# A change to a kernel

A Trainium2 kernel in raw Bass. Each change is traced through the code before it is run; then its result is given, and at the end why.

## The inputs

From the reference program:

~~~python
kernel_name = 'mk_decoder_postln_d4_seqx_r8_1f97e3'
~~~

The reference program's inputs, by name, type and shape:

~~~text
x: float32 [2, 512, 128]
ctx_1024: float32 [2, 154, 128]
itok_BxS2_0_2047: int32 [2, 154]
itok_BxS_0_511: int32 [2, 512]
mask_BxS2_bk0: bool [2, 154]
L0_attn_x_r: float32 [1, 1, 128]
L0_attn_x_w: float32 [1, 1, 128]
L0_attn_x_k: float32 [1, 1, 128]
L0_attn_x_v: float32 [1, 1, 128]
L0_attn_x_a: float32 [1, 1, 128]
L0_attn_x_g: float32 [1, 1, 128]
L0_attn_w0: float32 [1, 1, 128]
L0_attn_w1: float32 [128, 64]
L0_attn_w2: float32 [64, 128]
L0_attn_a0: float32 [1, 1, 128]
L0_attn_a1: float32 [128, 64]
L0_attn_a2: float32 [64, 128]
L0_attn_v0: float32 [1, 1, 128]
L0_attn_v1: float32 [128, 32]
L0_attn_v2: float32 [32, 128]
L0_attn_g1: float32 [128, 128]
L0_attn_g2: float32 [128, 128]
L0_attn_k_k: float32 [1, 1, 128]
L0_attn_k_a: float32 [1, 1, 128]
L0_attn_r_k: float32 [2, 64]
L0_attn_Wr: float32 [128, 128]
L0_attn_Wk: float32 [128, 128]
L0_attn_Wv: float32 [128, 128]
L0_attn_Wo: float32 [128, 128]
L0_attn_ln_w: float32 [128]
L0_attn_ln_b: float32 [128]
L0_xattn_ln_x_g: float32 [128]
L0_xattn_ln_x_b: float32 [128]
L0_xattn_ln_l_g: float32 [128]
L0_xattn_ln_l_b: float32 [128]
L0_xattn_q_gamma: float32 [64]
L0_xattn_k_gamma: float32 [64]
L0_xattn_W_q: float32 [128, 128]
L0_xattn_W_kv: float32 [128, 256]
L0_xattn_W_out: float32 [128, 128]
L0_xattn_b_out: float32 [128]
L0_ffn_router_w: float32 [32, 128]
L0_ffn_router_bias: float32 [32]
L0_ffn_gate_w: float32 [32, 128, 128]
L0_ffn_up_w: float32 [32, 128, 128]
L0_ffn_down_w: float32 [32, 128, 128]
L0_ffn_sgate_w: float32 [512, 128]
L0_ffn_sup_w: float32 [512, 128]
L0_ffn_sdown_w: float32 [128, 512]
L1_attn_w_Q: float32 [128, 128]
L1_attn_w_K: float32 [128, 128]
L1_attn_w_V: float32 [128, 128]
L1_xattn_Wq: float32 [128, 128]
L1_xattn_bq: float32 [128]
L1_xattn_Wk: float32 [128, 128]
L1_xattn_bk: float32 [128]
L1_xattn_Wv: float32 [128, 128]
L1_xattn_bv: float32 [128]
L1_xattn_Wo: float32 [128, 128]
L1_xattn_bo: float32 [128]
L1_ffn_Wqkv: float32 [6, 128, 3072]
L1_ffn_q_scale: float32 [6, 64]
L1_ffn_k_scale: float32 [6, 64]
L1_ffn_Wo: float32 [6, 1024, 128]
L1_ffn_ln_g: float32 [6, 128]
L1_ffn_ln_b: float32 [6, 128]
L1_ffn_W1: float32 [6, 128, 682]
L1_ffn_b1: float32 [6, 682]
L1_ffn_W2: float32 [6, 341, 128]
L1_ffn_b2: float32 [6, 128]
L2_attn_in_proj_weight: float32 [384, 128]
L2_attn_in_proj_bias: float32 [384]
L2_attn_out_w: float32 [128, 128]
L2_attn_out_b: float32 [128]
L2_attn_rel_pe: float32 [129, 8]
L2_xattn_Wq: float32 [128, 128]
L2_xattn_bq: float32 [128]
L2_xattn_Wk: float32 [128, 128]
L2_xattn_bk: float32 [128]
L2_xattn_Wv: float32 [128, 128]
L2_xattn_bv: float32 [128]
L2_xattn_Wo: float32 [128, 128]
L2_xattn_bo: float32 [128]
L2_ffn_W_experts: float32 [8, 128, 128]
L2_ffn_b_experts: float32 [8, 128]
L2_ffn_W_router: float32 [8, 128]
L2_ffn_b_router: float32 [8]
L3_attn_w_qkv: float32 [128, 3072]
L3_attn_w_gates: float32 [128, 16]
L3_attn_w_out: float32 [1024, 128]
L3_xattn_w_kv_comp: float32 [128, 32]
L3_xattn_w_q_down: float32 [128, 48]
L3_xattn_w_q_up: float32 [48, 1024]
L3_xattn_w_q_rope: float32 [48, 1024]
L3_xattn_w_k_up: float32 [32, 1024]
L3_xattn_w_k_rope: float32 [32, 64]
L3_xattn_w_v_up: float32 [32, 1024]
L3_xattn_w_out: float32 [1024, 128]
L3_ffn_proj: float32 [128, 16]
L3_ffn_C1: float32 [16, 64]
L3_ffn_Win1: float32 [129, 64]
L3_ffn_Wout1: float32 [512, 64]
L3_ffn_C2: float32 [16, 64]
L3_ffn_Win2: float32 [513, 64]
L3_ffn_Wout2: float32 [128, 64]
~~~

## The kernel

This version passes the check below. Parts that the changes do not touch are left out, as marked.

~~~python
from contextlib import ExitStack, contextmanager
import numpy as np
import concourse.bass as bass
from concourse import mybir
F32 = mybir.dt.float32
I32 = mybir.dt.int32
ALU = mybir.AluOpType
ACT = mybir.ActivationFunctionType
AX = mybir.AxisListType.X
P = 128
B = 2
S = 512
N = B * S
TILES = N // P
SK = 154
KT = 77
CT = B * SK
BIG = 3.0e37
BLK = 512
NB = N // BLK
LN_EPS = 1e-5
H16, D8 = 16, 8
D64 = 64
INNER = 1024
WC = INNER // P
DEPTH = 6
DI = 341
WIN = 32
REL = 64
EXT = 384
def shape_constants():
# ... lines 32 to 55 left out
    half = np.arange(0, D64, 2, dtype=np.float64)
# ... lines 57 to 87 left out
class Core:
# ... lines 89 to 92 left out
        self.const = {}
# ... lines 94 to 96 left out
    def buffer(self, mem, shape, name="work", dtype=F32):
        self.count += 1
        return mem.enter_context(self.nc.sbuf_tensor(f"{name}_{self.count}", list(shape), dtype))[:]
    def bank(self, i, n=1):
        return self.ps[:, i:i + n, :].rearrange("p b c -> p (b c)")
    @contextmanager
    def stage(self, *names):
# ... lines 104 to 111 left out
                def _(sp):
                    for tag, dst, src in orders:
                        sp.dma_start(dst, src).then_inc(self.fetched[tag][0], 16)
            if stale:
                @block.gpsimd
                def _(pool):
                    for s in stale:
                        pool.sem_clear(s)
# ... lines 120 to 129 left out
            def _(sp):
                for tag in tags:
                    sp.wait_ge(*self.fetched[tag])
# ... lines 133 to 145 left out
        def _(sp):
            for dst, src in pairs[0::2]:
                sp.dma_start(dst, src).then_inc(by_sync, 16)
            sp.wait_ge(by_sync, 16 * len(pairs[0::2]))
        if pairs[1::2]:
            @block.scalar
            def _(act):
                for dst, src in pairs[1::2]:
                    act.dma_start(dst, src).then_inc(by_act, 16)
                act.wait_ge(by_act, 16 * len(pairs[1::2]))
def products(core, jobs, ring=8):
# ... lines 157 to 167 left out
    with core.stage("product_done", "emptied_by_act", "emptied_by_dve") as (block, product_done, emptied_a, emptied_v):
# ... lines 169 to 180 left out
        def _(act):
            for j, (out, terms, func, scale, bias) in enumerate(jobs):
                if by_act[j]:
                    act.wait_ge(product_done, j + 1)
                    nc.scalar.activation(out, spot(j), func or ACT.Identity, scale=scale,
                                         bias=0.0 if bias is None else bias).then_inc(emptied_a, 1)
        @block.vector
        def _(dve):
            for j, (out, terms, func, scale, bias) in enumerate(jobs):
                if not by_act[j]:
                    dve.wait_ge(product_done, j + 1)
                    if bias is None:
                        ins = nc.vector.tensor_scalar(out, spot(j), scale, None, ALU.mult)
                    else:
                        ins = nc.vector.tensor_scalar(out, spot(j), scale, bias, ALU.mult, ALU.add)
                    ins.then_inc(emptied_v, 1)
def transposes(core, jobs, ring=8):
# ... lines 198 to 202 left out
    def whole(j):
        out, ins = jobs[j]
# ... lines 205 to 208 left out
    with core.stage("turned", "copied_by_act", "copied_by_dve") as (block, turned, copied_a, copied_v):
        @block.tensor
        def _(pe):
            for j, (out, ins) in enumerate(jobs):
                if j >= ring:
                    pe.wait_ge(copied_v if j % 2 else copied_a, (j - ring) // 2 + 1)
                for k, a in enumerate(ins):
                    mm = nc.tensor.transpose(spot(j, k), a, core.const["ident"][0:a.shape[0], 0:a.shape[0]])
                mm.then_inc(turned, 1)
        @block.scalar
        def _(act):
            for j in range(0, len(jobs), 2):
                act.wait_ge(turned, j + 1)
                nc.scalar.copy(jobs[j][0], whole(j)).then_inc(copied_a, 1)
        if len(jobs) > 1:
            @block.vector
            def _(dve):
                for j in range(1, len(jobs), 2):
                    dve.wait_ge(turned, j + 1)
                    nc.vector.tensor_copy(jobs[j][0], whole(j)).then_inc(copied_v, 1)
def normalise(core, src, dst, blocks, gain=None, shift=None, terms=None, bias=None, relu_eps=None):
    nc = core.nc
    eps = core.const["cols"][:, 0:1]
    with ExitStack() as mem:
        width = sum(b - a for a, b in blocks)
        centred = core.buffer(mem, [P, width])
        square = core.buffer(mem, [P, width])
        block, projected, summed, mean_done, centred_done, squared, var_done, rooted, dve_step, normed = \
            mem.enter_context(core.stage("projected", "residual_added", "mean_done", "centred", "squared", "var_done",
                                         "std_done", "dve_step", "normed"))
        def cols(t, k):
            a, b = blocks[k]
            return t[:, a:b]
        def own(t, k):
            a = blocks[0][0]
            return t[:, blocks[k][0] - a:blocks[k][1] - a]
        def bank(k, what):
            return core.bank(3 * (k % 2) + what)[:, 0:blocks[k][1] - blocks[k][0]]
        @block.tensor
        def _(pe):
            for k in range(len(blocks)):
                if k >= 2:
# ... lines 251 to 257 stand in the diff
                    pe.wait_ge(summed, k + 1)
                nc.tensor.matmul(bank(k, 1), core.const["mean"][:], cols(src, k), start=True, stop=True).then_inc(mean_done, 1)
            for k in range(len(blocks)):
                pe.wait_ge(squared, k + 1)
                nc.tensor.matmul(bank(k, 2), core.const["mean"][:], own(square, k), start=True, stop=True).then_inc(var_done, 1)
        @block.scalar
        def _(act):
            for k in range(len(blocks)):
                act.wait_ge(centred_done, k + 1)
                nc.scalar.activation(own(square, k), own(centred, k), ACT.Square).then_inc(squared, 1)
            for k in range(len(blocks)):
                act.wait_ge(var_done, k + 1)
                nc.scalar.activation(own(square, k), bank(k, 2), ACT.Sqrt, bias=eps).then_inc(rooted, 1)
        @block.vector
        def _(dve):
            link = chained(dve, dve_step)
            if terms:
                for k in range(len(blocks)):
                    dve.wait_ge(projected, k + 1)
                    if bias is None:
                        nc.vector.tensor_tensor(cols(src, k), bank(k, 0), cols(src, k), ALU.add).then_inc(summed, 1)
                    else:
                        nc.vector.scalar_tensor_tensor(cols(src, k), bank(k, 0), bias, cols(src, k), ALU.add, ALU.add) \
                            .then_inc(summed, 1)
                dve.wait_ge(summed, len(blocks))
            for k in range(len(blocks)):
                dve.wait_ge(mean_done, k + 1)
                nc.vector.tensor_tensor(own(centred, k), cols(src, k), bank(k, 1), ALU.subtract).then_inc(centred_done, 1)
            dve.wait_ge(centred_done, len(blocks))
            for k in range(len(blocks)):
                dve.wait_ge(rooted, k + 1)
                link(nc.vector.reciprocal(own(square, k), own(square, k)))
                ins = nc.vector.tensor_tensor(cols(dst, k), own(centred, k), own(square, k), ALU.mult)
                if gain is not None:
                    link(ins)
                    ins = nc.vector.tensor_scalar(cols(dst, k), cols(dst, k), gain, shift, ALU.mult, ALU.add)
                ins.then_inc(normed, 1)
XBLOCKS = [(0, BLK), (BLK, N)]
def attend(core, units, keytiles, out_width, outs, scale, parts_of=None, nk=None, lead=0, stream=None, scale_of=None):
# ... lines 297 to 299 left out
    G = 2 if 2 * nk <= BLK and 2 * kt * P <= BLK else 1
    groups = [units[i:i + G] for i in range(0, len(units), G)]
    n = len(groups)
    sb = -(-G * nk // BLK)
    tb = -(-G * kt * P // BLK)
    SR, TR = (3, 3) if sb == 1 else (2, 1)
    RING = 3
# ... lines 307 to 317 left out
    with ExitStack() as mem:
        prob = core.buffer(mem, [P, RING, G, lead + nk], "prob")
        turned = core.buffer(mem, [P, RING, G, kt * P], "turned")
# ... lines 321 to 329 left out
        def copied(eng, i):
            eng.wait_ge(copied_a if i % 2 else copied_v, i // 2 + 1)
        def spread(eng, copy, done, i):
# ... lines 333 to 335 left out
            for a, b, m in runs:
                ins = copy(turned[0:m, i % RING, :, P * a:P * b], turned_at(i)[0:m, :, P * a:P * b])
            ins.then_inc(done, 1)
        if stream:
            @block.sync
            def _(sp):
                for t in range(n * G // heads):
                    if t >= 2:
                        sp.wait_ge(max_found, heads // G * (t - 1))
                    for dst, src in stream(t):
                        sp.dma_start(dst, src).then_inc(streamed[t % 2], 16)
# ... lines 347 to 383 left out
        def _(act):
            for i in range(n):
# ... lines 386 to 390 left out
                for g, unit in enumerate(groups[i]):
                    src = masked[:, i % RING, g, :] if parts_of and parts_of(unit) else score(i)[:, g, :]
                    ins = nc.scalar.activation(prob[:, i % RING, g, lead:], src, ACT.Exp, bias=top[:, i % RING, 1, g:g + 1],
                                               scale=scale_of(groups[i])[:, g:g + 1] if scale_of else scale,
                                               accum_out=sums[:, i // per % 2, unit[1] % hb:unit[1] % hb + 1])
                ins.then_inc(probs_ready, 1)
# ... lines 397 to 402 left out
        def _(dve):
# ... lines 404 to 412 left out
            added = 0
# ... lines 414 to 416 left out
            for i in range(n):
# ... lines 418 to 424 left out
                if not (parts_of and parts_of(groups[i][0])):
                    ins = nc.vector.reduce_max(best, score(i), AX)
                else:
                    for g, unit in enumerate(groups[i]):
                        parts = parts_of(unit)
                        for k, (a, b, what) in enumerate(parts):
                            to = best[:, g:g + 1] if len(parts) == 1 else tops[:, k:k + 1]
                            into = masked[:, i % RING, g, a:b]
                            if what.shape[-1] == 1:
                                ins = nc.vector.tensor_scalar(into, score(i)[:, g, a:b], what, -BIG, ALU.add, ALU.max, accum_out=to)
                            else:
                                ins = nc.vector.tensor_tensor_reduce(into, score(i)[:, g, a:b], what, 1.0, -BIG, ALU.add, ALU.max, to)
                            if len(parts) > 1:
                                ins.then_inc(parts_added, 1)
                                added += 1
                        if len(parts) > 1:
                            dve.wait_ge(parts_added, added)
                            ins = nc.vector.reduce_max(best[:, g:g + 1], tops[:, 0:len(parts)], AX)
                ins.then_inc(max_found, 1)
                dve.wait_ge(max_found, i + 1)
                if scale_of:
                    ins = nc.vector.scalar_tensor_tensor(top[:, i % RING, 1, :], best, -1.0, scale_of(groups[i]), ALU.mult, ALU.mult)
                else:
                    ins = nc.vector.tensor_scalar(top[:, i % RING, 1, :], best, -scale, None, ALU.mult)
                ins.then_inc(max_negated, 1)
                if i >= ahead and (i - ahead) % 2 == 0:
                    spread(dve, nc.vector.tensor_copy, copied_v, i - ahead)
                if i >= per + ahead and (i - ahead) % per == 0:
                    finish((i - ahead) // per - 1)
            for i in range(n - ahead, n):
                if i % 2 == 0:
# ... lines 456 to 461 stand in the diff
    m = W.shape[1]
    return [plain(outT[0:m, a:min(a + BLK, n)], [(W[:], srcT[0:W.shape[0], a:min(a + BLK, n)])], func, scale, bias)
            for a in range(0, n, BLK)]
def l0_attn(core):
    nc, io = core.nc, core.io
    x = core.xT
    with ExitStack() as mem:
        sb = lambda shape, name="work": core.buffer(mem, shape, name)
        mix = sb([P, 6])
        vec = sb([P, 7])
        W = {n: sb([P, P]) for n in ("Wr", "Wk", "Wv", "Wo", "g1", "g2")}
# ... lines 473 to 480 left out
        xm = [sb([P, N]) for _ in range(6)]
        xr, xw, xk, xv, xa, xg = xm
        with core.stage("shifted", "dve_step") as (block, shifted, dve_step):
            @block.vector
            def _(dve):
                link = chained(dve, dve_step)
                v = xg[:].rearrange("p (b s) -> p b s", b=B)
                xx = x[:].rearrange("p (b s) -> p b s", b=B)
                nc.vector.tensor_scalar(v[:, :, 0:1], xx[:, :, 0:1], -1.0, None, ALU.mult).then_inc(shifted, 1)
                nc.vector.tensor_tensor(v[:, :, 1:S], xx[:, :, 0:S - 1], xx[:, :, 1:S], ALU.subtract).then_inc(shifted, 1)
                dve.wait_ge(shifted, 2)
                for i in range(6):
                    link(nc.vector.scalar_tensor_tensor(xm[i][:], xg[:], mix[:, i:i + 1], x[:], ALU.mult, ALU.add))
# ... lines 494 to 508 left out
        with core.stage("dve_step", "kk_squared", "norms_done", "rooted", "decay_ready", "act_step") as \
# ... lines 510 to 541 left out
            def _(pe):
                pe.wait_ge(kk_squared, 1)
                for n in range(NB):
                    nc.tensor.matmul(core.bank(n), hd[:], sq[:, BLK * n:BLK * n + BLK], start=True, stop=True) \
                        .then_inc(norms_done, 1)
            @block.scalar
            def _(act):
                for n in range(NB):
# ... lines 550 to 552 left out
                    nc.scalar.activation(sq[:, BLK * n:BLK * n + BLK], core.bank(n), ACT.Sqrt).then_inc(rooted, 1)
# ... lines 554 to 564 left out
        G = 16
# ... lines 566 to 573 left out
        with core.stage("cross_done", "cross_masked", "ones_set") as (block, cross_done, cross_masked, ones_set):
# ... lines 575 to 585 left out
            def _(dve):
                for i in range(16):
                    _, _, dst, mask = pairs[i // 4]
                    dve.wait_ge(cross_done, i + 1)
                    nc.vector.tensor_tensor(four(dst, i % 4), bank4(i % 8), row4(mask[:]), ALU.mult).then_inc(cross_masked, 1)
                for g in range(4):
                    nc.vector.tensor_copy(four(M_, g), row4(core.const["ident"][:])).then_inc(ones_set, 1)
                    nc.vector.tensor_copy(four(Y_, g), row4(core.const["ident"][:])).then_inc(ones_set, 1)
# ... lines 594 to 616 left out
            def _(act):
                for s in range(4 * LV):
                    act.wait_ge(lm_done, s + 1)
                    if s >= 4:
                        act.wait_ge(grown, s - 3)
                    nc.scalar.copy(four(T_, s % 4), bank4(s % 2)).then_inc(lm_copied, 1)
# ... lines 623 to 640 left out
        CH = S // P
        with core.stage("state_ready", "w_done", "w_copied", "sa_done", "sa_copied", "step_done", "y_copied", "dve_step") as \
# ... lines 643 to 645 left out
            hp = lambda i: slice(D64 * (i // 2), D64 * (i // 2) + D64)
# ... lines 647 to 676 left out
            def _(dve):
# ... lines 678 to 683 left out
                for c in range(CH):
# ... lines 685 to 689 left out
                    if c + 1 < CH:
# ... lines 691 to 694 left out
                        for b in range(B):
                            ins = nc.vector.tensor_scalar(state[:, b, :], state[:, b, :], comb[:, CH * b + c:CH * b + c + 1],
# ... lines 697 to 728 left out
            def _(act):
                act.wait_ge(var_ready, 1)
                nc.scalar.activation(var[:], var[:], ACT.Sqrt, bias=core.const["cols"][:, 1:2]).then_inc(rooted, 1)
        turn_tokens(core, xr, y)
        normalise(core, x, x, XBLOCKS, terms=[(W["Wo"][:], xr)])
def head_norm(core, a, width, gain, scale, floor):
    nc = core.nc
    blocks = [(c, min(c + BLK, width)) for c in range(0, width, BLK)]
# ... lines 737 to 750 left out
            def _(pe):
                for k, (c0, c1) in enumerate(blocks):
                    pe.wait_ge(squared, k + 1)
                    nc.tensor.matmul(core.bank(k)[:, 0:c1 - c0], core.const["head64"][:], sq[:, c0:c1], start=True, stop=True) \
                        .then_inc(summed, 1)
            @block.scalar
            def _(act):
                for k, (c0, c1) in enumerate(blocks):
                    act.wait_ge(summed, k + 1)
                    nc.scalar.activation(sq[:, c0:c1], core.bank(k)[:, 0:c1 - c0], ACT.Sqrt, scale=scale).then_inc(rooted, 1)
# ... lines 761 to 763 left out
PAIRED = [4 * q + i for q in range(4) for i in (0, 2, 1, 3)]
def l0_xattn(core):
    nc, io = core.nc, core.io
    L = lambda n: io["L0_xattn_" + n]
    NK = S + SK
    with ExitStack() as mem:
        sb = lambda shape, name="work": core.buffer(mem, shape, name)
        Wq, Wkv, Wo = sb([P, P], "Wq"), sb([P, 2 * P], "Wkv"), sb([P, P], "Wo")
# ... lines 772 to 776 left out
        xn, cn, qT, kT = sb([P, N]), sb([P, CT]), sb([P, N], "qT"), sb([P, B, NK], "kT")
# ... lines 778 to 792 left out
            def _(dve):
                link = chained(dve, dve_step)
                link(nc.vector.memset(mask[:, :, 0:S], 0.0))
                link(nc.vector.tensor_scalar(mask[:, :, S:NK], seen, BIG, -BIG, ALU.mult, ALU.add))
        units = []
        for t in range(TILES):
            for h in range(2):
                hp, b = slice(D64 * h, D64 * h + D64), t // 4
# ... lines 801 to 806 left out
        normalise(core, core.xT, core.xT, XBLOCKS, terms=[(Wo, xn)], bias=vec[:, 6:7])
# ... lines 808 to 837 left out
            def _(act):
                act.wait_ge(shifted, 1)
                nc.scalar.activation(logits, logits, ACT.Exp).then_inc(exp_done, 1)
def l0_ffn(core):
# ... lines 842 to 844 left out
    with ExitStack() as mem:
        sb = lambda shape, name="work": core.buffer(mem, shape, name)
# ... lines 847 to 858 left out
            def _(pe):
                for t in range(TILES):
                    mm = nc.tensor.matmul(core.bank(0)[:, E * t:E * t + E], x[:, P * t:P * t + P], router, start=True, stop=True)
                mm.then_inc(logits_done, 1)
            @block.vector
            def _(dve):
                dve.wait_ge(logits_done, 1)
                nc.vector.tensor_tensor(logits, core.bank(0)[:, 0:E * TILES].rearrange("p (t e) -> p t e", e=E),
                                        rbias.unsqueeze(1).broadcast_to([P, TILES, E]), ALU.add).then_inc(logits_out, 1)
# ... lines 868 to 872 left out
        cols = lambda i: slice(BLK * (i % 2), BLK * (i % 2) + BLK)
        with core.stage("inner_done", "silu_done", "hidden_ready", "down_done", "dve_step") as \
                (block, inner_done, silu_done, hidden_ready, down_done, dve_step):
            @block.tensor
            def _(pe):
                def inner(i):
# ... lines 879 to 898 left out
            def _(act):
                for i in range(U):
                    act.wait_ge(inner_done, i + 1)
                    if i >= 2:
                        act.wait_ge(hidden_ready, i - 1)
                    nc.scalar.activation(act_out[:, i % 2, :], core.bank(i % 2), ACT.Silu).then_inc(silu_done, 1)
            @block.vector
            def _(dve):
                link = chained(dve, dve_step)
                for i in range(U):
# ... lines 909 to 911 left out
                    ins = nc.vector.tensor_tensor(hidden[:, i % 2, :], core.bank(2 + i % 2), act_out[:, i % 2, :], ALU.mult)
                    if i < R:
                        link(ins)
                        ins = nc.vector.tensor_tensor(hidden[:, i % 2, :], core.bank(4 + i % 2), hidden[:, i % 2, :], ALU.mult)
                    ins.then_inc(hidden_ready, 1)
# ... lines 917 to 920 left out
def expand_heads(core, dst, src, width):
    nc = core.nc
    with core.stage("spread_dve", "spread_pool") as (block, by_dve, by_pool):
        @block.vector
        def _(dve):
            for h in range(H16):
                nc.vector.tensor_scalar(dst[:, h, :], src, core.const["headmask"][:, h:h + 1], None, ALU.mult).then_inc(by_dve, 1)
            dve.wait_ge(by_dve, H16)
def narrow_attention(core, qT, kTs, v, o_tok, keytiles, scale, width, parts_of=None, stream=None):
    with ExitStack() as mem:
        K = [core.buffer(mem, [P, H16, width], "k_heads") for _ in range(B)]
        for b in range(B):
            expand_heads(core, K[b], kTs[b], width)
        units = [(t, h, [(0, qT[:, P * t:P * t + P], K[t // 4][:, h, :], True, True)],
# ... lines 935 to 938 left out
def l1_attn(core):
    io = core.io
    with ExitStack() as mem:
        sb = lambda shape, name="work": core.buffer(mem, shape, name)
        W = {n: sb([P, P], n) for n in ("w_Q", "w_K", "w_V")}
# ... lines 944 to 948 left out
        narrow_attention(core, qT, [kT[:, S * b:S * b + S] for b in range(B)], [[v[:, 4 * b + i, :] for i in range(4)] for b in range(B)],
                         o, SELF_KEYS, D8 ** -0.5, S)
        turn_tokens(core, qT, o)
        normalise(core, core.xT, core.xT, XBLOCKS, terms=[(core.const["ident"], qT)])
def narrow_cross(core, layer, causal):
    io = core.io
    with ExitStack() as mem:
        sb = lambda shape, name="work": core.buffer(mem, shape, name)
        W = {n: sb([P, P], n) for n in ("Wq", "Wk", "Wv", "Wo")}
# ... lines 958 to 961 left out
        qT, kT, v, o = sb([P, N], "qT"), sb([P, CT], "kT"), sb([KT, 4, P], "v"), sb([P, TILES, P], "o")
        products(core, by_block(qT, W["Wq"], core.xT, None, 1.0, vec[:, 0:1]) + by_block(kT, W["Wk"], core.ctx, None, 1.0, vec[:, 1:2], CT)
                 + [plain(v[:, i, :], [(core.ctx[:, KT * i:KT * i + KT], W["Wv"])]) for i in range(4)])
        with core.stage("bias_added") as (block, bias_added):
            @block.vector
            def _(dve):
                core.nc.vector.tensor_tensor(v, v, bv[0:KT].unsqueeze(1).broadcast_to([KT, 4, P]), ALU.add).then_inc(bias_added, 1)
        parts_of = (lambda u: [(0, SK, core.const["xcausal"][:, u[0] % 4, :])] if u[0] % 4 < 2 else []) if causal else None
        narrow_attention(core, qT, [kT[:, SK * b:SK * b + SK] for b in range(B)], [[v[:, 2 * b + i, :] for i in range(2)] for b in range(B)],
                         o, XKEYS, D8 ** -0.5, SK, parts_of)
        turn_tokens(core, qT, o)
        normalise(core, core.xT, core.xT, XBLOCKS, terms=[(W["Wo"], qT)], bias=vec[:, 2:3])
def l1_xattn(core):
    narrow_cross(core, "L1_xattn_", True)
def l2_xattn(core):
    narrow_cross(core, "L2_xattn_", False)
def add_projection(core, dst, terms, bias=None):
    nc = core.nc
    with core.stage("projected", "added") as (block, projected, added):
        @block.tensor
# ... lines 982 to 988 stand in the diff
            for n in range(NB):
                d = dst[:, BLK * n:BLK * n + BLK]
                dve.wait_ge(projected, n + 1)
                if bias is None:
                    nc.vector.tensor_tensor(d, core.bank(n), d, ALU.add).then_inc(added, 1)
                else:
                    nc.vector.scalar_tensor_tensor(d, core.bank(n), bias, d, ALU.add, ALU.add).then_inc(added, 1)
def shift_tokens(core, dst, src):
    nc = core.nc
    with core.stage("shifted", "copied") as (block, shifted, copied):
        @block.vector
        def _(dve):
            d, s = (a[D64:P].rearrange("p (b s) -> p b s", b=B) for a in (dst, src))
            nc.vector.memset(d[:, :, 0:1], 0.0).then_inc(shifted, 1)
            nc.vector.tensor_copy(d[:, :, 1:S], s[:, :, 0:S - 1]).then_inc(shifted, 1)
        @block.scalar
        def _(act):
            nc.scalar.copy(dst[0:D64], src[0:D64]).then_inc(copied, 1)
def rotate(core, units):
    nc = core.nc
    with ExitStack() as mem:
        cosed, sined = core.buffer(mem, [P, 2, BLK], "cosed"), core.buffer(mem, [P, 2, BLK], "sined")
        w = lambda u: units[u][0].shape[-1]
        with core.stage("norm_spread", "scaled", "turned", "cos_taken", "sin_taken", "rotated") as \
                (block, norm_spread, scaled, turned, cos_taken, sin_taken, rotated):
            @block.tensor
            def _(pe):
                def spread(u):
                    if units[u][3]:
# ... lines 1018 to 1022 left out
                for u in range(len(units)):
                    if u + 1 < len(units):
                        spread(u + 1)
                    if units[u][3]:
# ... lines 1027 to 1029 left out
                    nc.tensor.matmul(core.bank(2 + u % 2)[:, 0:w(u)], core.const["rot"], units[u][0], start=True, stop=True).then_inc(turned, 1)
            @block.vector
            def _(dve):
                for u, (a, cos, sin, norm) in enumerate(units):
# ... lines 1034 to 1036 left out
                    dve.wait_ge(turned, u + 1)
                    if u >= 2:
                        dve.wait_ge(rotated, u - 1)
                    nc.vector.tensor_tensor(sined[:, u % 2, 0:w(u)], core.bank(2 + u % 2)[:, 0:w(u)], sin, ALU.mult).then_inc(sin_taken, 1)
            @block.gpsimd
            def _(pool):
                for u, (a, cos, sin, norm) in enumerate(units):
                    pool.wait_ge(turned, u + 1)
                    nc.gpsimd.tensor_tensor(cosed[:, u % 2, 0:w(u)], a, cos, ALU.mult).then_inc(cos_taken, 1)
                    pool.wait_ge(cos_taken, u + 1)
                    pool.wait_ge(sin_taken, u + 1)
                    nc.gpsimd.tensor_tensor(a, cosed[:, u % 2, 0:w(u)], sined[:, u % 2, 0:w(u)], ALU.add).then_inc(rotated, 1)
                pool.wait_ge(rotated, len(units))
def local_projections(core, Wqkv, gains, xs, q, k, v, lengths):
    nc = core.nc
    work = [(t, kind) for t in range(TILES) for kind in (0, 1, 2)]
# ... lines 1053 to 1059 stand in the diff
        made = lambda u: core.bank(2 * (u % 2), 2)
        back = lambda s: core.bank(4 + 2 * (s % 2), 2)
        by_head = lambda a: a.rearrange("p (h d) -> p h d", h=H16)
        @block.tensor
        def _(pe):
            def project(u):
                t, kind = work[u]
                if u >= 2:
                    t2, kind2 = work[u - 2]
# ... lines 1069 to 1072 left out
                for half in range(2):
                    mm = nc.tensor.matmul(made(u)[:, BLK * half:BLK * half + BLK], xs[:, P * t:P * t + P],
                                          Wqkv[:, INNER * kind + BLK * half:INNER * kind + BLK * half + BLK], start=True, stop=True)
                mm.then_inc(projected, 1)
            def turn(s):
                if s % 2:
                    pe.wait_ge(scaled, s // 2 + 1)
                else:
                    pe.wait_ge(added, s + 1)
# ... lines 1082 to 1088 stand in the diff
                t, kind = work[u]
                if t >= 1 and kind >= 1:
                    turn(2 * t - 3 + kind)
            turn(2 * TILES - 2)
            turn(2 * TILES - 1)
        @block.scalar
        def _(act):
            def copy_back(s):
# ... lines 1097 to 1106 stand in the diff
                    nc.scalar.copy(v[:, t, :], made(u)).then_inc(values_out, 1)
                else:
                    s = 2 * t + kind
                    if s >= 2:
                        act.wait_ge(summed, s - 1)
                    nc.scalar.activation(square[:, kind, :], made(u), ACT.Square).then_inc(squared, 1)
                if kind == 2:
                    act.wait_ge(summed, 2 * t + 2)
                    nc.scalar.activation(lengths[:, 1, t, :], lengths[:, 1, t, :], ACT.Sqrt).then_inc(rooted, 1)
# ... lines 1116 to 1120 left out
            nc.scalar.activation(lengths[:, 0], lengths[:, 0], ACT.Sqrt).then_inc(rooted, 1)
# ... lines 1122 to 1125 left out
        def _(dve):
            for side in range(2):
                nc.vector.tensor_tensor(table[:, side], core.const["xpos"][:, side],
                                        gains[:, side].unsqueeze(1).broadcast_to([P, 4, 2, D64]), ALU.mult).then_inc(tables_ready, 1)
            dve.wait_ge(tables_ready, 2)
            def invert_keys(t):
                dve.wait_ge(rooted, t + 1)
                one = lengths[:, 1, t, :]
                nc.vector.tensor_scalar(one, one, 1e-12, None, ALU.max).then_inc(floored, 1)
                dve.wait_ge(floored, t + 1)
                nc.vector.reciprocal(one, one).then_inc(inverted, 1)
            for u, (t, kind) in enumerate(work):
                if kind == 2:
                    continue
                s = 2 * t + kind
# ... lines 1141 to 1151 stand in the diff
                nc.vector.reduce_sum(lengths[:, kind, t, :], by_head(square[:, kind, :]), AX).then_inc(summed, 1)
                if kind == 0 and t >= 1:
                    invert_keys(t - 1)
            invert_keys(TILES - 1)
            dve.wait_ge(rooted, TILES + 1)
            all_q = lengths[:, 0]
            nc.vector.tensor_scalar(all_q, all_q, 1e-12, None, ALU.max).then_inc(floored, 1)
            dve.wait_ge(floored, TILES + 1)
            nc.vector.reciprocal(all_q, all_q).then_inc(inverted, 1)
            dve.wait_ge(inverted, TILES + 1)
            nc.vector.tensor_scalar(all_q, all_q, 8.0, None, ALU.mult).then_inc(floored, 1)
        @block.gpsimd
        def _(pool):
# ... lines 1165 to 1175 stand in the diff
def l1_ffn(core):
    nc, io = core.nc, core.io
    x = core.xT
    D = lambda n: io["L1_ffn_" + n]
    with ExitStack() as mem:
        sb = lambda shape, name="work": core.buffer(mem, shape, name)
# ... lines 1182 to 1223 stand in the diff
                    @block.tensor
                    def _(pe):
                        for s, (j, m, n) in enumerate(parts):
                            if s >= 2:
                                pe.wait_ge(gated, s - 1)
                            for half in range(2):
                                mm = nc.tensor.matmul(core.bank(2 * (s % 2) + half)[0:m], W1[:, DI * half + P * j:DI * half + P * j + m],
                                                      xn[:, BLK * n:BLK * n + BLK], start=True, stop=True)
                            mm.then_inc(inner_done, 1)
                    @block.scalar
                    def _(act):
                        for s, (j, m, n) in enumerate(parts):
                            act.wait_ge(inner_done, s + 1)
                            if s >= 2:
                                act.wait_ge(gated, s - 1)
                            nc.scalar.activation(gelu[0:m, s % 2, :], core.bank(2 * (s % 2) + 1)[0:m], ACT.Gelu,
                                                 bias=vec[0:m, 6 + j:7 + j]).then_inc(gelu_done, 1)
                    @block.vector
                    def _(dve):
                        for s, (j, m, n) in enumerate(parts):
                            dve.wait_ge(gelu_done, s + 1)
                            nc.vector.scalar_tensor_tensor(prod[0:m, j, BLK * n:BLK * n + BLK], core.bank(2 * (s % 2))[0:m],
                                                           vec[0:m, 3 + j:4 + j], gelu[0:m, s % 2, :], ALU.add, ALU.mult).then_inc(gated, 1)
                add_projection(core, x, [(W2[0:m, j, :], prod[0:m, j, :]) for j, m in ((0, P), (1, P), (2, DI - 2 * P))], vec[:, 2:3])
            core.settle()
        normalise(core, x, x, XBLOCKS, terms=[(core.const["ident"], start)])
def l2_attn(core):
# ... lines 1251 to 1253 left out
    with ExitStack() as mem:
        sb = lambda shape, name="work": core.buffer(mem, shape, name)
        W, Wo, vec, bv, rel = sb([P, 3 * P], "Wqkv"), sb([P, P], "Wo"), sb([P, 3], "vec"), sb([P, P], "bv"), sb([P, EXT], "rel")
# ... lines 1257 to 1266 left out
            def _(dve):
                link = chained(dve, dve_step)
                link(nc.vector.tensor_tensor(v, v, bv.unsqueeze(1).broadcast_to([P, TILES, P]), ALU.add))
                link(nc.vector.tensor_scalar(qT, qT, float(1.0 / np.sqrt(D8)), None, ALU.mult))
        with ExitStack() as inner:
# ... lines 1272 to 1274 left out
            with core.stage("bias_done", "out_by_act", "out_by_dve", "stored_even", "stored_odd", "edges_kept") as \
# ... lines 1276 to 1289 left out
                def _(act):
                    for u in range(0, TILES * H16, 2):
                        t, h = u // H16, u % H16
                        act.wait_ge(bias_done, u + 1)
                        if h == 0 and t >= 2:
                            act.wait_ge(stored[t % 2], 16 * (t // 2))
                            act.wait_ge(kept, t - 1)
                        nc.scalar.copy(rows[:, t % 2, h, :], core.bank(u % 8)[:, 0:EXT]).then_inc(by_act, 1)
                @block.vector
                def _(dve):
                    for u in range(1, TILES * H16, 2):
# ... lines 1301 to 1306 left out
                        if h == H16 - 1:
                            dve.wait_ge(by_act, H16 // 2 * (t + 1))
                            dve.wait_ge(by_dve, H16 // 2 * (t + 1))
                            nc.vector.tensor_copy(edges[:, t, :, :], rows[:, t % 2, :, 0:EXT - 1:EXT - 2]).then_inc(kept, 1)
                @block.sync
                def _(sp):
                    for t in range(TILES):
                        sp.wait_ge(by_act, H16 // 2 * (t + 1))
                        sp.wait_ge(by_dve, H16 // 2 * (t + 1))
                        sp.dma_start(scratch.ap()[t].rearrange("(p c) -> p c", p=P), rows[:, t % 2].rearrange("p h c -> p (h c)")) \
                            .then_inc(stored[t % 2], 16)
                    for one in stored:
                        sp.wait_ge(one, 8 * TILES)
# ... lines 1320 to 1336 left out
        normalise(core, core.xT, core.xT, XBLOCKS, terms=[(Wo, qT)], bias=vec[:, 2:3])
def l2_ffn(core):
# ... lines 1339 to 1341 left out
    with ExitStack() as mem:
        sb = lambda shape, name="work": core.buffer(mem, shape, name)
# ... lines 1344 to 1350 left out
            def _(pe):
                for t in range(TILES):
                    mm = nc.tensor.matmul(core.bank(0)[:, E * t:E * t + E], x[:, P * t:P * t + P], router, start=True, stop=True)
                mm.then_inc(logits_done, 1)
            @block.vector
            def _(dve):
                dve.wait_ge(logits_done, 1)
                nc.vector.tensor_tensor(logits, core.bank(0)[:, 0:E * TILES].rearrange("p (t e) -> p t e", e=E),
                                        rbias.unsqueeze(1).broadcast_to([P, TILES, E]), ALU.add).then_inc(logits_out, 1)
# ... lines 1360 to 1362 left out
        cols = lambda i: slice(BLK * (i % 2), BLK * (i % 2) + BLK)
# ... lines 1364 to 1392 left out
def l3_attn(core):
# ... lines 1394 to 1396 left out
    with ExitStack() as mem:
        sb = lambda shape, name="work": core.buffer(mem, shape, name)
        W, Wg, Wo = sb([P, 3 * INNER], "Wqkv"), sb([P, H16], "Wg"), sb([P, WC, P], "Wo")
# ... lines 1400 to 1404 left out
        with ExitStack() as inner:
# ... lines 1406 to 1408 left out
                def _(dve):
                    nc.vector.memset(v[:, :, :, D64:D64 + 1], 1.0).then_inc(ones_set, 1)
# ... lines 1411 to 1420 left out
            with core.stage("scores_ready", "tanh_done", "exp_done", "masked", "values_done", "inverted", "head_out") as \
                    (block, scores_ready, tanh_done, exp_done, masked, values_done, inverted, head_out):
                @block.tensor
                def _(pe):
                    def scores(u):
                        b, h = u // H16, u % H16
                        hp, c = slice(D64 * (h % 2), D64 * (h % 2) + D64), h // 2
# ... lines 1428 to 1483 left out
        normalise(core, x, x, XBLOCKS, terms=[(Wo[:, c, :], q[:, c, :]) for c in range(WC)])
def l3_xattn(core):
# ... lines 1486 to 1489 left out
    with ExitStack() as mem:
        sb = lambda shape, name="work": core.buffer(mem, shape, name)
        W = {n: sb(list(io["L3_xattn_" + n].shape), n) for n in ("w_kv_comp", "w_q_down", "w_q_up", "w_q_rope", "w_k_up", "w_k_rope", "w_v_up", "w_out")}
# ... lines 1493 to 1521 left out
        units = []
        for t in range(TILES):
            for h in PAIRED:
                c, hp, b = h // 2, slice(D64 * (h % 2), D64 * (h % 2) + D64), t // 4
# ... lines 1526 to 1530 left out
        normalise(core, x, x, XBLOCKS, terms=[(W["w_out"][:, c, :], qn[:, c, :]) for c in range(WC)])
def l3_ffn(core):
# ... lines 1533 to 1535 left out
    with ExitStack() as mem:
        sb = lambda shape, name="work": core.buffer(mem, shape, name)
        F = lambda n: io["L3_ffn_" + n]
        names = {"proj": [P, E], "C": [E, 2, R], "Win1": [P, R], "Wout1": [R, O], "Win2": [P, 4, R], "Wout2": [R, P], "bias": [R, 2]}
        W = {n: sb(s, n) for n, s in names.items()}
# ... lines 1541 to 1591 left out
            def _(act):
                act.wait_ge(var_ready, 1)
                nc.scalar.activation(m, m, ACT.Sqrt, bias=core.const["cols"][:, 0:1]).then_inc(std_done, 1)
                act.wait_ge(delta_ready, 1)
                nc.scalar.activation(t1, t1, ACT.Sqrt).then_inc(root_done, 1)
# ... lines 1597 to 1603 left out
                def _(dve):
                    nc.vector.tensor_tensor(a, a, g[:, i, :], ALU.mult).then_inc(done, 1)
        gated(z1, 0)
        products(core, [j for c in range(4) for j in by_block(h[:, c, :], W["Wout1"][:, P * c:P * c + P], z1, ACT.Gelu)])
# ... lines 1608 to 1610 left out
        normalise(core, x, x, XBLOCKS, terms=[(W["Wout2"], z2)])
# ... lines 1612 to 1614 left out
    core = Core(nc, io)
    with ExitStack() as mem:
        sb = lambda shape, name="work": core.buffer(mem, shape, name)
        core.xT = sb([P, N])
        core.ctx = sb([P, CT])
# ... lines 1620 to 1633 left out
        core.consts = consts
# ... lines 1635 to 1640 left out
                def _(sp):
                    sp.dma_start(io["out"].rearrange("b (t p) f -> p (b t) f", p=P), y[:]).then_inc(stored, 16)
                    sp.wait_ge(stored, 16)
# ... lines 1644 to 1713 left out
~~~

## The check

Each version is built for the chip and then run in the instruction-level simulator with its race detector on. The run must end, and the outputs must be finite and agree with the reference within bounds. A version can fail by a data race, a semaphore race, a deadlock, NaN or inf, wrong values, a read of memory that it has not written, or a refusal by the build. The simulator fills memory that was never written with NaN and refuses most reads of bytes that still belong to an earlier tile.

## Change 1, to the kernel above

~~~diff
--- before.py
+++ after.py
@@ -251,7 +251,7 @@
                     pe.wait_ge(normed, k - 1)
                 if terms:
                     for i, (lhsT, rhs) in enumerate(terms):
-                        mm = nc.tensor.matmul(bank(k, 0), lhsT, cols(rhs, k), start=(i == 0), stop=(i == len(terms) - 1))
+                        mm = nc.tensor.matmul(bank(k, 0), lhsT, columns(rhs, *blocks[k]), start=(i == 0), stop=(i == len(terms) - 1))
                     mm.then_inc(projected, 1)
             for k in range(len(blocks)):
                 if terms:
@@ -456,6 +456,8 @@
                     spread(dve, nc.vector.tensor_copy, copied_v, i)
             for k in range((n - 1 - ahead) // per, n // per):
                 finish(k)
+def columns(a, lo, hi):
+    return a[:, lo:hi] if len(a.shape) == 2 else a[:, lo // P:hi // P, :]
 def plain(out, terms, func=None, scale=1.0, bias=None):
     return out, terms, func, scale, bias
 def by_block(outT, W, srcT, func=None, scale=1.0, bias=None, n=N):
@@ -982,7 +984,7 @@
         def _(pe):
             for n in range(NB):
                 for i, (lhsT, rhs) in enumerate(terms):
-                    mm = nc.tensor.matmul(core.bank(n), lhsT, rhs[:, BLK * n:BLK * n + BLK], start=(i == 0), stop=(i == len(terms) - 1))
+                    mm = nc.tensor.matmul(core.bank(n), lhsT, columns(rhs, BLK * n, BLK * n + BLK), start=(i == 0), stop=(i == len(terms) - 1))
                 mm.then_inc(projected, 1)
         @block.vector
         def _(dve):
@@ -1053,7 +1055,7 @@
     with ExitStack() as mem:
         sb = lambda shape, name: core.buffer(mem, shape, name)
         table = sb([P, 2, 4, 2, D64], "table")
-        square, cosed, sined = sb([P, 2, INNER], "square"), sb([P, 4, INNER], "cosed"), sb([P, 2, INNER], "sined")
+        square, cosed, sined = sb([P, 2, INNER], "square"), sb([P, 3, INNER], "cosed"), sb([P, 2, INNER], "sined")
         block, tables_ready, projected, squared, rotated, summed, floored, rooted, inverted, added, scaled, turned, copied, values_out = mem.enter_context(
             core.stage("tables_ready", "projected", "squared", "rotated", "summed", "floored", "rooted", "lengths_inverted", "added", "keys_scaled", "turned",
                        "turned_copied", "values_copied"))
@@ -1082,7 +1084,7 @@
                 if s >= 2:
                     pe.wait_ge(copied, s - 1)
                 for c in range(WC):
-                    mm = nc.tensor.transpose(back(s)[:, P * c:P * c + P], cosed[:, s % 4, P * c:P * c + P], core.const["ident"])
+                    mm = nc.tensor.transpose(back(s)[:, P * c:P * c + P], cosed[:, s % 3, P * c:P * c + P], core.const["ident"])
                 mm.then_inc(turned, 1)
             for u in range(len(work)):
                 project(u)
@@ -1097,10 +1099,13 @@
                 t, side = s // 2, s % 2
                 act.wait_ge(turned, s + 1)
                 if side == 0:
-                    dst = q[:, :, P * t:P * t + P]
-                else:
-                    dst = k[:, :, t // 4, WIN + P * (t % 4):WIN + P * (t % 4) + P]
-                nc.scalar.copy(dst, back(s).rearrange("p (c q) -> p c q", c=WC)).then_inc(copied, 1)
+                    nc.scalar.copy(q[:, t].rearrange("p c q -> p (c q)"), back(s)).then_inc(copied, 1)
+                    return
+                for odd in range(2):
+                    half = slice(D64 * odd, D64 * odd + D64)
+                    ins = nc.scalar.copy(k[half, odd::2, t // 4, WIN + P * (t % 4):WIN + P * (t % 4) + P],
+                                         back(s)[half].rearrange("p (c q) -> p c q", c=WC))
+                ins.then_inc(copied, 1)
             for u, (t, kind) in enumerate(work):
                 act.wait_ge(projected, u + 1)
                 if kind == 2:
@@ -1141,11 +1146,11 @@
                 dve.wait_ge(squared, s + 1)
                 if s >= 2:
                     dve.wait_ge(added, s - 1)
-                if s >= 4:
-                    dve.wait_ge(turned, s - 3)
+                if s >= 3:
+                    dve.wait_ge(turned, s - 2)
                 a = by_head(made(u))
                 tab = lambda i, lo, hi: table[:, kind, t % 4, i, lo:hi].unsqueeze(1).broadcast_to([P, H16, hi - lo])
-                nc.vector.tensor_tensor(by_head(cosed[:, s % 4, :]), a, tab(0, 0, D64), ALU.mult)
+                nc.vector.tensor_tensor(by_head(cosed[:, s % 3, :]), a, tab(0, 0, D64), ALU.mult)
                 sines = by_head(sined[:, kind, :])
                 nc.vector.tensor_tensor(sines[:, :, 0:32], a[:, :, 32:64], tab(1, 0, 32), ALU.mult)
                 nc.vector.tensor_tensor(sines[:, :, 32:64], a[:, :, 0:32], tab(1, 32, 64), ALU.mult).then_inc(rotated, 1)
@@ -1165,11 +1170,11 @@
             def scale_keys(t):
                 pool.wait_ge(added, 2 * t + 2)
                 pool.wait_ge(inverted, t + 1)
-                keys = by_head(cosed[:, (2 * t + 1) % 4, :])
+                keys = by_head(cosed[:, (2 * t + 1) % 3, :])
                 nc.gpsimd.tensor_tensor(keys, keys, lengths[:, 1, t, :].unsqueeze(2).broadcast_to([P, H16, D64]), ALU.mult).then_inc(scaled, 1)
             for s in range(2 * TILES):
                 pool.wait_ge(rotated, s + 1)
-                nc.gpsimd.tensor_tensor(cosed[:, s % 4, :], cosed[:, s % 4, :], sined[:, s % 2, :], ALU.add).then_inc(added, 1)
+                nc.gpsimd.tensor_tensor(cosed[:, s % 3, :], cosed[:, s % 3, :], sined[:, s % 2, :], ALU.add).then_inc(added, 1)
                 if s >= 2 and s % 2 == 0:
                     scale_keys(s // 2 - 1)
             scale_keys(TILES - 1)
@@ -1182,42 +1187,44 @@
         start = sb([P, N], "start")
         Wqkv, Wo, W1, W2, vec = sb([P, 3 * INNER], "Wqkv"), sb([P, WC, P], "Wo"), sb([P, 2 * DI], "W1"), sb([P, 3, P], "W2"), sb([P, 9], "vec")
         gains = sb([P, 2, 2, D64], "gains")
+        k = sb([P, H16, B, WIN + S], "keys")
         load(core, core.consts(mem, "xpos", "band"))
-        with core.stage("copied") as (block, copied):
-            @block.vector
-            def _(dve):
-                nc.vector.tensor_copy(start, x).then_inc(copied, 1)
-        xs = sb([P, N], "shifted")
+        with core.stage("copied", "cleared") as (block, copied, cleared):
+            @block.vector
+            def _(dve):
+                nc.vector.memset(k[:, 0:H16 // 2], 0.0).then_inc(cleared, 1)
+            @block.gpsimd
+            def _(pool):
+                nc.gpsimd.memset(k[:, H16 // 2:], 0.0).then_inc(cleared, 1)
+                pool.wait_ge(cleared, 2)
+            @block.scalar
+            def _(act):
+                nc.scalar.copy(start, x).then_inc(copied, 1)
         core.settle()
         with nc.Fori(0, DEPTH) as i:
             load(core, [(Wqkv, D("Wqkv")[i]), (Wo, D("Wo")[i]), (W1, D("W1")[i]), (W2, D("W2")[i]), (vec, D("vec")[i]),
                         (gains, D("gains")[i].unsqueeze(0).broadcast_to([P, 2, 2, D64]))])
-            shift_tokens(core, xs, x)
             with ExitStack() as inner:
                 ib = lambda shape, name: core.buffer(inner, shape, name)
-                q, k, v = ib([P, WC, N], "q"), ib([P, WC, B, WIN + S], "k"), ib([P, TILES, INNER], "v")
-                with core.stage("cleared") as (block, cleared):
-                    @block.vector
-                    def _(dve):
-                        nc.vector.memset(k[:, :, :, 0:WIN], 0.0).then_inc(cleared, 1)
-                lengths = ib([P, 2, TILES, H16], "lengths")
-                local_projections(core, Wqkv, gains, xs, q, k, v, lengths)
-                o = ib([P, TILES, INNER], "o")
+                q, v, lengths = ib([P, TILES, WC, P], "q"), ib([P, TILES, INNER], "v"), ib([P, 2, TILES, H16], "lengths")
+                with ExitStack() as early:
+                    xs = core.buffer(early, [P, N], "shifted")
+                    shift_tokens(core, xs, x)
+                    local_projections(core, Wqkv, gains, xs, q, k, v, lengths)
                 units = []
                 for t in range(TILES):
-                    for h in PAIRED:
-                        b, j, c, hp = t // 4, t % 4, h // 2, slice(D64 * (h % 2), D64 * (h % 2) + D64)
+                    for h in range(H16):
+                        b, j = t // 4, t % 4
                         own, before = v[:, t, D64 * h:D64 * h + D64], v[:, max(t - 1, 0), D64 * h:D64 * h + D64]
-                        units.append((t, h, [(0, q[hp, c, P * t:P * t + P], k[hp, c, b, P * j:P * j + P + WIN], True, True)], [before, own]))
-                attend(core, units, [(0, P), (P, P)], D64, lambda t: o[:, t, :], 1.0,
+                        units.append((t, h, [(0, q[:, t, h // 2, :], k[:, h, b, P * j:P * j + P + WIN], True, True)], [before, own]))
+                attend(core, units, [(0, P), (P, P)], D64, lambda t: q[:, t].rearrange("p c q -> p (c q)"), 1.0,
                        lambda u: [(0, P + WIN, core.const["band"][:, min(u[0] % 4, 1), :])], nk=P + WIN, lead=P - WIN,
-                       scale_of=lambda g: lengths[:, 0, g[0][0], g[0][1]:g[-1][1] + 1:2])
-                transposes(core, [(q[:, c, P * t:P * t + 4 * P], [o[:, t + i, P * c:P * c + P] for i in range(4)])
-                                  for c in range(WC) for t in (0, 4)])
-                add_projection(core, x, [(Wo[:, c, :], q[:, c, :]) for c in range(WC)])
-            shift_tokens(core, xs, x)
+                       scale_of=lambda g: lengths[:, 0, g[0][0], g[0][1]:g[-1][1] + 1])
+                transposes(core, [(q[:, t, c:c + 4, :], [q[:, t, c + i, :] for i in range(4)]) for t in range(TILES) for c in (0, 4)])
+                add_projection(core, x, [(Wo[:, c, :], q[:, :, c, :]) for c in range(WC)])
             with ExitStack() as inner:
-                xn, gelu, prod = (core.buffer(inner, s, n) for s, n in (([P, N], "xn"), ([P, 2, BLK], "gelu"), ([P, 3, N], "prod")))
+                xs, xn, gelu, prod = (core.buffer(inner, s, n) for s, n in (([P, N], "shifted"), ([P, N], "xn"), ([P, 2, BLK], "gelu"), ([P, 3, N], "prod")))
+                shift_tokens(core, xs, x)
                 normalise(core, xs, xn, XBLOCKS, vec[:, 0:1], vec[:, 1:2])
                 parts = [(j, min(P, DI - P * j), n) for j in range(3) for n in range(NB)]
                 with core.stage("inner_done", "gelu_done", "gated") as (block, inner_done, gelu_done, gated):
~~~

### Trace

1. The hunks in order.
   - `normalise` and `add_projection` take their moving operand through a new module-level `columns`.
   - `cosed` shrinks from 4 to 3 slots, with its indices and the `turned` wait.
   - `copy_back` writes `q` as [P, TILES, WC, P], and writes `k` per head as two half-partition copies.
   - `k` becomes [P, H16, B, WIN+S], is allocated before the loop, and is cleared once by DVE and Pool. ACT now copies `start`.
   - `xs` moves into two inner scopes and `o` disappears: `attend` writes into `q`.
   - The head order becomes 0..15, `scale_of` loses its step of 2, and `transposes` works in place with 3-D outputs.

2. `columns(a, lo, hi)`. The 2-D branch is the old slice. The visible `normalise` terms (`xr`, `xn`, `q[:, c, :]`, `qn[:, c, :]`, `z2`, `qT`, `start`) are all 2-D. For `q[:, :, c, :]`, shape [128, 8, 128], n=0 gives tiles 0:4 and n=1 gives tiles 4:8, so 4*128 = 512 moving columns go into one 512-column bank. Token order is t*128+q, the order of `dst`. Partitions come from dim 0 and the later dims step inside the row, so the operand is legal.

3. Does the ring of three lose data? DVE at s waits `turned >= s - 2`, so turns 0..s-3 have finished; slot s%3 was last used by s-3. At s=3, slot 0 waits for turn 0. At s=8, slot 2 waits for `turned >= 6`, turn 5. At s=15, slot 0 waits for 13, turn 12. An odd turn itself waits on `scaled`, so Pool's write to the key slot precedes it. An even turn waits on `added`. Pool's `scale_keys(t-1)` uses slot (2t-1)%3 beside the add of 2t, a different slot. No overwrite remains.

4. Can the tighter wait deadlock? PE issues turn(2t-2) after project(3t+1), and turn(2t-1) after project(3t+2).
   - DVE s=2t needs turn(2t-3), issued after project(3t-1), which is earlier than project(3t).
   - DVE s=2t+1 needs turn(2t-2). That needs `added >= 2t-1`, already reachable because Pool has the rotated data of s=2t-2, and `copied >= 2t-3`, copies from an earlier round.
   - For t=1: project(4), then turn(0) waits `added >= 1`, then DVE s=3 runs.
   - turn(1) needs `scaled >= 1`, which needs the add of s=2 and `inverted >= 1`. `invert_keys(0)` is issued after the sum of s=2, before s=3. `rooted >= 1` needs `summed >= 2`, already given.
   - At the end, turn(14) and turn(15) need only adds and `scale_keys(7)`.
   The exact release waits in `project` and the places of `copy_back` are left out; the kind-0 release needs DVE s=2t, which does not need the new turn. No cycle appears in the printed lines.

5. `copy_back`. Query side: `q[:, t]` flattened is 1024 contiguous words, as is `back(s)` over two banks. Chunk c holds heads 2c and 2c+1 on partitions 0-63 and 64-127. Key side: odd=0 writes k[0:64, 0,2,..,14], odd=1 writes k[64:128, 1,3,..,15]; each is [64, 8, 128] against the same shape from PSUM. Head 2c+odd receives chunk c. Only the second copy increments `copied`. The Trainium skill (TensorE: Matmul & The Clock Gate) says the ScalarE queue is strict FIFO, so the first copy is ahead of that increment, and both read banks that PE refills only after `copied >= s - 1`.

6. Who writes the other half of each key head? DVE's memset covers heads 0..7 and Pool's covers 8..15, full width and all 128 partitions, before the loop. The loop writes only `k[half, odd::2, ..., WIN + ...]`, so the opposite half and the first 32 columns stay zero in all six trips. A K=128 product of `q[:, t, h//2, :]` with `k[:, h, ...]` therefore sums only head h's 64 features; the other head's finite values meet zeros. For t=7, h=15: j=3, columns 384:544, end exactly at 544.

7. The clearing stage: two engines increment `cleared`, and Pool waits for 2. Could one engine's increment meet it alone? Each adds 1 and the total is 2, so both are required. That holds Pool until both memsets are complete. `copied` has no waiter, as in `shift_tokens`; `core.settle()` follows. GpSimd memset touches SBUF only.

8. Head order. nk=160 and kt=2 give 320 <= 512 and 512 <= 512, so G=2. Groups are (0,1), (2,3), ..., (14,15), and `lengths[:, 0, t, h:h+2]` has two columns, matching the `top` width. Formerly PAIRED kept the two matmuls of a group in one row half, since different row tiles writing one bank collide (the Trainium skill's PSUM page). Now every score matmul uses all 128 rows, so that hazard is gone. Each group member is a complete start/stop matmul on disjoint columns.

9. Writing outputs over `q[:, t]`. Head h's output occupies flat columns 64h..64h+63, inside chunk h//2. Is that chunk still needed? `finish(k)` runs after the groups of block k have produced values, hence after probabilities, maxima and scores. The whole pair sharing a chunk sits in one group, so no odd head reads a chunk its even partner already overwrote. Other tiles have other `t`. `finish` itself is left out, but the `unit[1] % hb` index fits heads taken in ascending blocks, and `per` counts whole groups.

10. In-place `transposes`: job (t, c) reads four [128,128] blocks at c..c+3 into one bank, raises `turned`, then one engine copies to the same four blocks. No other job touches them, so the read is ordered before the write. The result is feature-by-token, as `add_projection` wants. `whole(j)` is partly left out; whether it shapes itself to a 3-D output cannot be read. Both sides hold 512 elements per partition.

11. `xs`. It is written by `shift_tokens` before `local_projections`; the second `xs` is written after `add_projection` updated x and before `normalise` reads it. Same sequence as before.

12. Space at the peak, in `local_projections`, in bytes. Outer: xT 4096, ctx 1232, start 4096, Wqkv 12288, Wo 4096, W1 2728, W2 1536, vec 36, gains 1024, k 16*2*544*4 = 69632, xpos 4096, band 1280: 106140. Inner: q 32768, v 32768, lengths 1024: 172700. Then xs 4096, table 4096, square 8192, cosed 12288, sined 8192: 209564. Against about 212,800 that leaves about 3,200. `ident` and `mean` take 1024 and `cols` a few bytes, leaving about 2.2 KB. Other resident constants are in omitted lines. A fourth `cosed` slot would overrun, which explains the three. During `attend`, prob 6144, turned 6144 and masked about 3840 sit on 172700, comfortably below.

13. Weighing. No certain fault was found. The remaining risks are a build refusal from unseen resident constants, or from a shape check in the 3-D copy. The riskiest new access is the output written over `q[:, t]`, closed by the score, maximum, probability and value chain before `finish` and by pairs sharing a group; the ring is closed by `dve.wait_ge(turned, s - 2)`. The forecast is a pass.

Verdict before the run: it passes the check (chance of passing: 81 in 100).

### Result

The version passed the check.

## Why change 1 passed

A near version failed with a semaphore race:

~~~text
SemaphoreRace: Pool (I-9804) clears semaphore 169:cleared_202 from 2 to 0 but is not ordered after these increments of it, which may then land after it:
  Pool (I-9779) (incremented it to 2)
~~~

From that version to this one:

~~~diff
--- before.py
+++ after.py
@@ -1197,4 +1197,5 @@
             def _(pool):
                 nc.gpsimd.memset(k[:, H16 // 2:], 0.0).then_inc(cleared, 1)
+                pool.wait_ge(cleared, 2)
             @block.scalar
             def _(act):
~~~

The likeliest place to break was the new clearing stage. `nc.gpsimd.memset(k[:, H16 // 2:], 0.0).then_inc(cleared, 1)` raises `cleared` when the memset completes. A later stage reuses stale semaphores through `pool.sem_clear(s)`, issued on the same engine. Without a wait, nothing ties that clear to Pool's own increment.

The near version lacks only `pool.wait_ge(cleared, 2)`. Its message says that Pool (I-9804) clears `cleared_202` from 2 to 0, unordered after the increment by Pool (I-9779), which may land after the clear. I-9779 is likely this memset, the only Pool instruction in that stage that increments the semaphore. DVE's increment is not listed, so it was likely ordered by the end of the stage, in lines left out.

With the wait, Pool passes only at 2. Each engine adds one, so both increments have landed before Pool goes on to any clear. The deciding rule comes from the message: a clear must be ordered after every earlier increment of its semaphore. The Trainium skill's PSUM page agrees in kind: the sequencer waits for dispatch, not completion, of earlier engine instructions. The rest holds by `dve.wait_ge(turned, s - 2)` for the ring of three, and by the zeros left in the other half of each key head.

On a chip. No chip run of this version is shown, and a pass in the simulator leaves that open.

The trace in hindsight. Step 7 touched the deciding line and its count of 2 is right, but it asked only whether one increment could meet the wait; it never considered the later `sem_clear`, which is what the near version's message is about.

Step 4 is false in "need only adds and `scale_keys(7)`": `pe.wait_ge(copied, s - 1)` also applies, so turn(14) needs `copied` at 13 and turn(15) at 14. Neither makes a cycle.

Steps 4, 9, 10 and 12 rested partly on left-out lines: the waits in `project`, `finish`, `whole(j)` and the resident constants. The pass settles for the simulator and build that the space suffices, the 3-D copy is accepted and no deadlock arises. The sum of 209564 bytes, about 3,200 below about 212,800, recounts correctly.

To carry over. When a change makes Pool increment a stage semaphore, check that a wait for that increment (Pool's own, or another engine's before the stage ends) or an explicit Pool drain comes before Pool can reach a `sem_clear` of the same semaphore, even if no engine needs the value.
